# Two-stream transformer block with windowed, linear and full attention plus routed experts

A Trainium2 kernel in raw Bass, and a series of changes to it. Each change is traced through the code, then its result is given.

The kernel handles eight sequences as four pairs, and each pair occupies three 128-token tiles. Stream A runs windowed attention, a linear-attention layer and an MLP, while stream F runs full attention, the router logits and the last layer norm of the previous pair. Each stream has four PSUM banks, and `all_pairs` interleaves their steps in the same order on Tensor, Scalar, Vector and Pool, partly inside a hardware loop. After the pairs, tokens are scattered to expert rows, eight experts run two per turn, and the results are gathered and weighted. Explicit semaphores order the work, with thresholds built by `need` and `need_last` from the turn index.

## The inputs

The reference program's inputs, by name, type and shape:

~~~text
x: float32 [8, 3, 128, 128]
txt: float32 [8, 128, 192]
L0_tok_W: float32 [192, 768]
L0_tok_b: float32 [192]
L0_attn_ln1_g: float32 [192]
L0_attn_ln1_b: float32 [192]
L0_attn_attn_qkv_w: float32 [192, 576]
L0_attn_attn_qkv_b: float32 [576]
L0_attn_attn_proj_w: float32 [192, 192]
L0_attn_attn_proj_b: float32 [192]
L0_attn_ssm_qkv_w: float32 [192, 576]
L0_attn_ssm_qkv_b: float32 [576]
L0_attn_ssm_out_w: float32 [192, 192]
L0_attn_ssm_out_b: float32 [192]
L0_attn_ssm_ln_g: float32 [192]
L0_attn_ssm_ln_b: float32 [192]
L0_attn_out_w: float32 [192, 192]
L0_attn_out_b: float32 [192]
L0_attn_mlp_w1: float32 [192, 768]
L0_attn_mlp_b1: float32 [768]
L0_attn_mlp_w2: float32 [768, 192]
L0_attn_mlp_b2: float32 [192]
L0_attn_lnm_g: float32 [192]
L0_attn_lnm_b: float32 [192]
L0_ffn_ln1_w: float32 [192]
L0_ffn_ln1_b: float32 [192]
L0_ffn_ln2_w: float32 [192]
L0_ffn_ln2_b: float32 [192]
L0_ffn_attn_qkv_w: float32 [192, 576]
L0_ffn_attn_qkv_b: float32 [576]
L0_ffn_attn_proj_w: float32 [192, 192]
L0_ffn_attn_proj_b: float32 [192]
L0_ffn_w_g: float32 [192, 8]
L0_ffn_exp_fc_w: float32 [8, 192, 768]
L0_ffn_exp_fc_b: float32 [8, 1, 768]
L0_ffn_exp_proj_w: float32 [8, 768, 192]
L0_ffn_exp_proj_b: float32 [8, 1, 192]
~~~

## The kernel

This version passes the check below. Parts that the changes do not touch are left out, as marked.

~~~python
from contextlib import ExitStack
from types import SimpleNamespace
import concourse.bass as bass
from concourse import mybir
ALU = mybir.AluOpType
ACT = mybir.ActivationFunctionType
F32 = mybir.dt.float32
BF16 = mybir.dt.bfloat16
I32 = mybir.dt.int32
AX = mybir.AxisListType.X
P = 128
D = 192
HALF = 96
HEADS, HD = 12, 16
GROUPS, GH = 3, 4
BATCH, IMG, TXT = 8, 64, 128
SEQ = IMG + TXT
PAIRS, TILES = BATCH // 2, 3
COLS = 2 * SEQ
TOKENS = BATCH * SEQ
KT = 768 // P
HID = 4 * D
MT = HID // P
WINDOW = 64
EXPERTS = 8
CAP = 2 * 5 * TOKENS // (4 * EXPERTS)
CAP += CAP % 2
SLOT_TILES = 4
SLOTS = CAP // SLOT_TILES
EPS = 1e-5
SCALE = HD ** -0.5
ELU_EPS = 1e-4
DUMP = EXPERTS * CAP
ROWS = DUMP + 2 * TOKENS
W_FULL = SEQ + TXT + TXT
W_WIN = 2 * IMG + TXT + TXT
assert SLOTS <= P and CAP <= 512
TILE_AT = (P, 0, 2 * P)
IMG_COLS = (slice(TXT, SEQ), slice(SEQ, SEQ + IMG))
TXT_COLS = (slice(0, TXT), slice(SEQ + IMG, COLS))
def tile_cols(ap, t):
    return ap[:, TILE_AT[t]:TILE_AT[t] + P]
def seen_by_image(ap, s, kind, at=0):
    if kind == "full":
        return ap[:, s * SEQ - at:(s + 1) * SEQ - at]
    if s == 1:
        return ap[:, SEQ - at:SEQ + 2 * IMG - at]
    return ap[:, 0:2 * TXT].rearrange("p (a b) -> p a b", a=2)[:, :, 0:IMG]
def build(nc, d, out):
    ctx = ExitStack()
    with ctx:
        def sb(name, shape, dt=F32):
            return ctx.enter_context(nc.sbuf_tensor(name, shape, dt))
        SEM, PER = {}, {}
        def sem(name, per=1):
            SEM[name] = ctx.enter_context(nc.semaphore(name))
            PER[name] = per
            return SEM[name]
        def need(eng, name, i, k=None):
            eng.wait_ge(SEM[name], i * PER[name] + (PER[name] if k is None else k))
        def need_last(eng, name, i):
            if isinstance(i, int) and i == 0:
                return
            eng.wait_ge(SEM[name], i * PER[name])
        def apart(eng):
            eng.wait_ge(SEM["setup_pool"], FILLS)
        identf = sb("identf", [P, P])
        identb = sb("identb", [P, P], BF16)
# ... lines 69 to 89 left out
        LN1, LNS, LNM, LNF1, LNF2 = range(5)
        def cut(buf, at, a, b):
            return buf[:, at:at + a * b].rearrange("p (a b) -> p a b", a=a)
        def stream(n):
            c = SimpleNamespace(n=n)
            c.ps = ctx.enter_context(nc.psum_tensor(f"ps_{n}", [P, 4, 512], F32))
# ... lines 96 to 102 left out
                                ("xnT", [HALF + 1, 2, COLS])):
                setattr(c, name, sb(f"{name}_{n}", shape))
            return c
        A, F = stream("a"), stream("f")
        A.kind, F.kind = "win", "full"
        A.w, F.w = "attn", "ffn"
        hA = sb("hA", [P, TILES, D])
        hF = sb("hF", [P, TILES, D])
        xT_in = sb("xT_in", [P, KT, P])
        e_ssm = sb("e_ssm", [P, 2, COLS])
        r_ssm = sb("r_ssm", [P, COLS])
        aoT = sb("aoT", [HALF, 2, COLS])
        uT = sb("uT", [HALF + 1, 2, COLS])
        sohat = sb("sohat", [P, TILES, D])
        x2 = sb("x2", [P, TILES, D])
        hs = sb("hs", [P, TILES, D])
        g_work = sb("g_work", [P, MT * COLS])
        gT = cut(g_work, 0, MT, COLS)
        x1 = sb("x1", [P, TILES, D])
        hx_all = sb("hx_all", [P, PAIRS, TILES, D])
        xh_all = sb("xh_all", [P, PAIRS, TILES, D])
        logits = sb("logits", [P, PAIRS, TILES, EXPERTS])
        def ln(name, src, dst):
            L = SimpleNamespace(name=name, src=src, dst=dst)
            L.st = sb(f"{name}_st", [P, TILES, 6])
            L.mv = sb(f"{name}_mv", [P, TILES, 2])
            L.ve = sb(f"{name}_ve", [P, TILES])
            L.rs = sb(f"{name}_rs", [P, TILES])
            for s, per in (("stats", TILES), ("aggr", TILES), ("var", 1), ("rstd", 1), ("out", TILES)):
                sem(f"{name}_{s}", per)
            return L
        a0 = ln("a0", lambda t: hA[:, t, :], lambda t: A.xln[:, t, :])
        a1 = ln("a1", lambda t: A.xln[:, t, :], lambda t: A.xhat[:, t, :])
# ... lines 136 to 156 left out
        FILLS = 15
        ready = sem("setup_pool")
        loads = ["const", "tok", "attn", "ssm", "mlp", "ffn"]
        LOADED = {n: 0 for n in loads}
        for n in loads:
            sem("ld_" + n)
        xb_dram = nc.dram_tensor("xb_rows", [ROWS, D], F32, kind="Internal").ap()
        ob_dram = nc.dram_tensor("ob_rows", [EXPERTS * CAP, D], F32, kind="Internal").ap()
        zrow = g_work[:, 0:EXPERTS * CAP // P * D // 10]
        R = SimpleNamespace()
        NT = PAIRS * TILES
        for name, shape, dt in (("m", [P, 2, NT], F32), ("eq", [P, NT, EXPERTS], F32),
                                ("cand", [P, NT, EXPERTS], F32), ("mc", [P, NT], F32),
                                ("first", [P, 2, NT, EXPERTS], F32), ("l2", [P, NT, EXPERTS], F32),
                                ("fb", [P, PAIRS, TILES, 2, EXPERTS], BF16), ("dm", [P, NT], F32), ("ex", [P, NT], F32),
                                ("den", [P, NT], F32), ("p", [P, 2, NT], F32),
                                ("base", [P, PAIRS + 1, 2, EXPERTS], F32),
                                ("tot", [P, PAIRS, 2, EXPERTS], F32),
                                ("rank", [P, PAIRS, TILES, 2, EXPERTS], F32),
# ... lines 176 to 210 left out
        f_steps = ([("ln0", 0), ("ln1", 0), ("xT", 0), ("qkv", 0)]
                   + [(s, g) for g in range(GROUPS) for s in ("S", "M", "ST", "PV")]
                   + [("fproj", 0), ("ln2", 0), ("x2T", 0), ("logit", 0)])
        def steps(parts, ia, jf):
            na = len(a_steps) if ia is not None else 0
            nf = len(f_steps) if jf is not None else 0
            turns = sorted([((k + 0.5) / na, 0, k) for k in range(na)] + [((k + 0.5) / nf, 1, k) for k in range(nf)])
            for _, which, k in turns:
                name, g = (a_steps, f_steps)[which][k]
                part = parts.get(("af"[which], name))
                if part:
                    part((ia, jf)[which], g)
        def all_pairs(eng, parts):
            steps(parts, 0, None)
            steps(parts, 1, 0)
            with eng.Fori(1, PAIRS - 1) as j:
                steps(parts, j + 1, j)
            steps(parts, None, PAIRS - 1)
        block = ctx.enter_context(nc.Block())
        def stored(n, j):
            return sum(16 * (2 if m % TILES == 0 else 1) for m in range(n) if m % 2 == j)
        @block.sync
        def _(sp):
            def load(n, dst, src):
                LOADED[n] += 16
                sp.dma_start(dst, src).then_inc(SEM["ld_" + n], 16)
            def a_in(i):
                need_last(sp, "h0_ps", i)
                sp.dma_start(xT_in[:], d.xT[i]).then_inc(SEM["x_in"], 16)
                need_last(sp, "hs", i)
                need_last(sp, "a0_out", i)
                sp.dma_start(hA[:, 1:3, :], d.txt[i]).then_inc(SEM["txt_in"], 16)
# ... lines 243 to 277 left out
            def expert_in(u, j):
                need_last(sp, f"e{j}_fc_ps", u)
                sp.dma_start(w_fc[j][:], d.e_fc[2 * u + j]).then_inc(SEM[f"e{j}_fc_in"], 16)
                need_last(sp, f"e{j}_pj_ps", u)
                sp.dma_start(w_pj[j][:], d.e_pj[2 * u + j]).then_inc(SEM[f"e{j}_pj_in"], 16)
                need_last(sp, f"e{j}_ob", u)
                sp.dma_start(b_pj[j][:], d.e_bpj[2 * u + j].to_broadcast([P, D])).then_inc(SEM[f"e{j}_bp_in"], 16)
            def rows_in(u, j):
                need_last(sp, f"e{j}_xbT_ps", u)
                rows = xb_dram[0:EXPERTS * CAP, :].rearrange("(e t s) n -> e s t n", e=EXPERTS, s=SLOTS)
                sp.dma_start(xb[j], rows[2 * u + j]).then_inc(SEM[f"e{j}_xb_in"], 16)
            def rows_out(u, j):
                need(sp, f"e{j}_ob", u)
                rows = ob_dram.rearrange("(e t s) n -> e s t n", e=EXPERTS, s=SLOTS)
                sp.dma_start(rows[2 * u + j], ob[j]).then_inc(SEM[f"e{j}_st"], 16)
# ... lines 293 to 306 left out
            for n in range(NT):
                p, t = n // TILES, n % TILES
                sp.wait_ge(SEM["yout"], n + 1)
                if t == 0:
                    for b in range(2):
                        sp.dma_start(out[2 * p + b, 0:IMG, :], y_out[b * IMG:(b + 1) * IMG, n % 2, :]).then_inc(ysto[n % 2], 16)
                else:
                    sp.dma_start(out[2 * p + t - 1, IMG:SEQ, :], y_out[:, n % 2, :]).then_inc(ysto[n % 2], 16)
            for j in range(2):
                sp.wait_ge(ysto[j], stored(NT, j))
        @block.tensor
        def _(pe):
            def mm(out_, lhsT, rhs, start=True, stop=True, skip=False):
                return pe.matmul(out_, lhsT, rhs, start=start, stop=stop, skip_group_check=skip)
            def wait_loads(*names):
                for n in names:
                    pe.wait_ge(SEM["ld_" + n], LOADED[n])
# ... lines 324 to 330 left out
            def halves(out_, w, xT, stop=True):
                mm(out_, w(0, HALF), xT(0, HALF), True, False)
                return mm(out_, w(1, HALF + 1), xT(1, HALF + 1), False, stop)
            def a_h0(i, g):
# ... lines 335 to 339 left out
                for k in range(KT):
                    mm(A.ps[:, 0, 0:D], xT_in[:, k, :], w_tok[:, k, :], k == 0, False)
                mm(A.ps[:, 0, 0:D], ones_row[:], b_tok[:], False, True).then_inc(SEM["h0_ps"], 1)
            def xT(c):
                n = c.n
                def part(i, g):
                    if c is A:
                        if isinstance(i, int):
                            wait_loads("const")
                        need(pe, "h0", i)
                    else:
                        need_last(pe, "lg", i)
                    turn(c, c.xhat, f"{n}1_out", f"{n}_xT_ps", i)
                return part
            def qkv(c, w, done, free):
                def part(i, g):
                    if isinstance(i, int):
                        wait_loads(w)
                    if w != "ssm":
                        need(pe, f"{c.n}_xT", i)
                    for m in range(6):
                        free(i, m)
                        j = (m % 2) * GROUPS + m // 2
                        halves(c.ps[:, m % 4, 0:COLS], lambda s, k: w_qk[w][0:k, s, j, :],
                               lambda s, k: c.xnT[0:k, s, :]).then_inc(SEM[done], 1)
                    for t in range(TILES):
                        free(i, 6 + t)
                        halves(c.ps[:, (6 + t) % 4, 0:D], lambda s, k: tile_cols(c.xnT[0:k, s, :], t),
                               lambda s, k: w_v[w][0:k, s, :]).then_inc(SEM[done], 1)
                return part
            def free_soft(c):
                def free(i, m):
                    if m >= 4:
                        need(pe, f"{c.n}_{'qk'[m % 2]}", i, (m - 4) // 2 + 1)
                return free
            def free_ssm(i, m):
                if m == 1 or m == 2:
                    need(pe, "ao", i)
                if m >= 4:
                    need(pe, "s_exp", i, m - 3)
                    need(pe, "s_relu", i, m - 3)
            def S(c):
                n = c.n
                def part(i, g):
                    if g == 0:
                        need(pe, f"{n}_q", i)
                        need(pe, f"{n}_k", i)
                        need(pe, f"{n}_v", i)
                    else:
                        need(pe, f"{n}_OT", i, g)
                    for b in range(GH):
                        mm(c.ps[:, b, 0:448], identb[:], mask[c.kind][:], True, True)
                    for b in range(GH):
                        r = slice(32 * b, 32 * b + HD)
                        q, k = c.qT[r, g, :], c.kT[r, g, :]
                        for s in range(2):
                            mm(c.ps[IMG * s:IMG * (s + 1), b, 0:IMG], q[:, IMG_COLS[s]], k[:, IMG_COLS[s]],
                               False, True, True)
                        for s in range(2):
                            last = mm(c.ps[:, b, IMG + s * SEQ:IMG + (s + 1) * SEQ], q[:, TXT_COLS[s]],
                                      k[:, s * SEQ:(s + 1) * SEQ], False, True, True)
                    last.then_inc(SEM[f"{n}_S_ps"], 1)
                return part
            def M(c):
                n = c.n
                def part(i, g):
                    need(pe, f"{n}_negm", i, 2 * g + 2)
                    for t in range(TILES):
                        last = pe.transpose(tile_cols(c.ps[:, 0, 0:COLS], t), c.negm[:, t, :], identf[:])
                    last.then_inc(SEM[f"{n}_M_ps"], 1)
                return part
            def scoresT(c, rows, kind, i, g, masked):
                w0 = 2 * IMG if kind == "win" else SEQ
                if masked:
# ... lines 414 to 426 left out
            def ST(c):
                n = c.n
                def part(i, g):
                    need(pe, f"{n}_qa", i, g + 1)
                    scoresT(c, HD + 1, c.kind, i, g, True).then_inc(SEM[f"{n}_ST_ps"], 1)
                return part
            def values(c, kind, g):
                w0 = 2 * IMG if kind == "win" else SEQ
                for b in range(GH):
                    h = GH * g + b
                    for s in range(2):
                        o = c.ps[32 * b:32 * b + 32, s, :]
                        r = slice(IMG * s, IMG * s + IMG)
                        mm(o[:, TXT_COLS[s].start - s * SEQ:TXT_COLS[s].stop - s * SEQ], c.V[:, 1 + s, h, :],
                           c.PT[:, b, w0 + s * TXT:w0 + (s + 1) * TXT], True, False, True)
                        last = mm(seen_by_image(o, s, kind, s * SEQ), c.V[r, 0, h, :], c.PT[r, b, 0:w0], False, True, True)
                return last
            def PV(c):
                n = c.n
                def part(i, g):
                    need(pe, f"{n}_PT", i, g + 1)
                    values(c, c.kind, g).then_inc(SEM[f"{n}_PV_ps"], 1)
                return part
            def a_proj(i, g):
                need(pe, "a_OT", i)
                for s in range(2):
                    for k in range(GROUPS):
                        last = mm(A.ps[0:HALF, 1 + s, 0:COLS], w_proj["attn"][:, k, s * HALF:(s + 1) * HALF],
                                  A.OT[:, k, :], k == 0, k == GROUPS - 1)
                    last.then_inc(SEM["ao_ps"], 1)
            def a_sST(i, g):
                if g == 0:
                    need(pe, "s_phi", i)
                    need(pe, "s_v", i)
                else:
                    need(pe, "s_OT", i, g)
                scoresT(A, HD, "full", i, g, False).then_inc(SEM["s_ST_ps"], 1)
            def a_sPV(i, g):
                need(pe, "s_PT", i, g + 1)
                values(A, "full", g).then_inc(SEM["s_PV_ps"], 1)
            def a_so(i, g):
                need(pe, "s_OT", i)
                for t in range(TILES):
                    for k in range(GROUPS):
                        mm(A.ps[:, 1 + t, 0:D], tile_cols(A.OT[:, k, :], t), w_proj["ssm"][:, k, :], k == 0, False)
                    mm(A.ps[:, 1 + t, 0:D], ones_row[:], b_so[:], False, True).then_inc(SEM["so_ps"], 1)
            def a_soT(i, g):
                need(pe, "so_out", i)
                turn(A, sohat, "so_out", "soT_ps", i)
            def a_out(i, g):
                need(pe, "u", i)
                for t in range(TILES):
                    halves(A.ps[:, 1 + t, 0:D], lambda s, k: tile_cols(uT[0:k, s, :], t),
                           lambda s, k: w_out[0:k, s, :]).then_inc(SEM["out_ps"], 1)
            def a_mT(i, g):
                if isinstance(i, int):
                    wait_loads("mlp")
                turn(A, A.xhat, "am_out", "mT_ps", i)
# ... lines 485 to 491 left out
            def a_m2(i, g):
                need(pe, "gelu", i)
                for t in range(TILES):
                    for m in range(MT):
                        last = mm(A.ps[:, t, 0:D], tile_cols(gT[:, m, :], t), w_m2[:, m, :], m == 0, m == MT - 1)
                    last.then_inc(SEM["m2_ps"], 1)
            def f_proj(i, g):
                need(pe, "f_OT", i)
                for t in range(TILES):
                    for k in range(GROUPS):
                        last = mm(F.ps[:, 1 + t, 0:D], tile_cols(F.OT[:, k, :], t), w_proj["ffn"][:, k, :],
                                  k == 0, k == GROUPS - 1)
                    last.then_inc(SEM["fp_ps"], 1)
            def f_x2T(i, g):
                turn(F, F.xhat, "f2_out", "x2T_ps", i)
            def f_logit(i, g):
                need(pe, "x2T", i)
                for t in range(TILES):
                    o = F.ps[:, 2, t * EXPERTS:(t + 1) * EXPERTS]
                    for s in range(2):
                        last = mm(o, tile_cols(F.xnT[0:HALF, s, :], t), w_g[:, s, :], s == 0, s == 1)
                last.then_inc(SEM["lg_ps"], 1)
            all_pairs(pe, {
                ("a", "h0"): a_h0, ("a", "xT"): xT(A), ("a", "qkv"): qkv(A, "attn", "a_qkv_ps", free_soft(A)),
# ... lines 516 to 527 left out
            for s in range(TILES):
                last = mm(A.ps[:, 3, 0:64], onesb[:], R.fb[:, :, s, :, :], s == 0, s == TILES - 1)
            last.then_inc(SEM["rank_ps"], 1)
            def expert(u, j):
                n = f"e{j}_"
                need(pe, n + "xb_in", u)
                if j == 0:
                    need_last(pe, "e1_xbT", u)
                else:
                    need(pe, "e0_xbT", u)
                for s in range(2):
                    for t in range(SLOT_TILES):
                        last = pe.transpose(A.ps[0:HALF, s, t * SLOTS:(t + 1) * SLOTS],
                                            xb[j][:, t, s * HALF:(s + 1) * HALF], identf[0:SLOTS, 0:SLOTS])
                    last.then_inc(SEM[n + "xbT_ps"], 1)
                need(pe, n + "xbT", u)
                need(pe, n + "fc_in", u)
                for m in range(MT):
                    if m >= 4:
                        need(pe, n + "he", u, m - 3)
                    ps = (A.ps[:, 2 + m % 4, :] if m % 4 < 2 else F.ps[:, m % 4 - 2, :])
                    halves(ps[:, 0:CAP], lambda s, k: w_fc[j][0:k, s, m * P:(m + 1) * P],
                           lambda s, k: xbT[j][0:k, s, :]).then_inc(SEM[n + "fc_ps"], 1)
                need(pe, n + "he", u)
                need(pe, n + "pj_in", u)
                if j == 1:
                    need(pe, "e0_ob", u)
                else:
                    need_last(pe, "e1_ob", u)
                for t in range(SLOT_TILES):
                    if t >= 2:
                        need(pe, n + "ob", u, t - 1)
                    for m in range(MT):
                        last = mm(F.ps[0:SLOTS, 2 + t % 2, 0:D], heT[:, m, t * SLOTS:(t + 1) * SLOTS],
                                  w_pj[j][:, m, :], m == 0, m == MT - 1)
                    last.then_inc(SEM[n + "pj_ps"], 1)
            pe.wait_ge(SEM["slots"], 1)
            for j in range(2):
                expert(0, j)
            with pe.Fori(1, EXPERTS // 2) as u:
                for j in range(2):
                    expert(u, j)
        @block.scalar
        def _(act):
            def copy(dst, src):
                return act.activation(dst, src, ACT.Copy)
            def scaled(c, which, ps_name, done, i, dst):
                if isinstance(i, int):
                    act.wait_ge(SEM["ld_const"], LOADED["const"])
# ... lines 577 to 581 left out
            def a_h0(i, g):
                need(act, "h0_ps", i)
                need_last(act, "hs", i)
                need_last(act, "a0_out", i)
                copy(hA[:, 0, :], A.ps[:, 0, 0:D]).then_inc(SEM["h0"], 1)
            def xT(c, which):
                def part(i, g):
                    if c is A:
                        need_last(act, "m1_ps", i)
                    else:
                        need_last(act, "lg_ps", i)
                    scaled(c, which, f"{c.n}_xT_ps", f"{c.n}_xT", i, c.xnT)
                return part
            def qkv(c):
                n = c.n
                def part(i, g):
                    for m in range(3):
                        need(act, f"{n}_qkv_ps", i, 2 * m + 1)
                        copy(c.qT[:, m, :], c.ps[:, (2 * m) % 4, 0:COLS]).then_inc(SEM[f"{n}_q"], 1)
                    for t in range(TILES):
                        need(act, f"{n}_qkv_ps", i, 7 + t)
                        copy(c.V[:, t, :, 0:HD], c.ps[:, (6 + t) % 4, 0:D].rearrange("p (h e) -> p h e", e=HD))\
                            .then_inc(SEM[f"{n}_v"], 1)
# ... lines 605 to 608 left out
                def part(i, g):
                    need(act, f"{n}_ST_ps", i, g + 1)
                    if g:
                        need(act, f"{n}_PV_ps", i, g)
                    act.activation(c.PT[:, :, 0:w], c.ps[:, :, 0:w], ACT.Exp, scale=SCALE)\
                       .then_inc(SEM[f"{n}_PT"], 1)
                return part
            def a_proj(i, g):
                for s in range(2):
                    need(act, "ao_ps", i, s + 1)
                    act.activation(aoT[:, s, :], A.ps[0:HALF, 1 + s, 0:COLS], ACT.Identity,
                                   bias=affine[:, LNS, 1, s:s + 1]).then_inc(SEM["ao"], 1)
            def a_sqkv(i, g):
                for m in range(6):
                    need(act, "s_qkv_ps", i, m + 1)
                    if m >= 2:
                        need(act, "s_phi", i, m - 1)
                    act.activation(e_ssm[:, m % 2, :], A.ps[:, m % 4, 0:COLS], ACT.Exp).then_inc(SEM["s_exp"], 1)
                for t in range(TILES):
                    need(act, "s_qkv_ps", i, 7 + t)
                    copy(A.V[:, t, :, 0:HD], A.ps[:, (6 + t) % 4, 0:D].rearrange("p (h e) -> p h e", e=HD))\
                        .then_inc(SEM["s_v"], 1)
            def a_mT(i, g):
                scaled(A, LNM, "mT_ps", "mT", i, A.xnT)
            def a_m1(i, g):
                if isinstance(i, int):
                    act.wait_ge(SEM["zfill"], 160)
                for m in range(MT):
                    need(act, "m1_ps", i, m + 1)
                    act.activation(gT[:, m, :], A.ps[:, (m + 2) % 4, 0:COLS], ACT.Gelu).then_inc(SEM["gelu"], 1)
            def f_x2T(i, g):
                scaled(F, LNF2, "x2T_ps", "x2T", i, F.xnT)
# ... lines 641 to 645 left out
            act.wait_ge(SEM["dm"], 1)
            act.activation(R.ex[:], R.dm[:], ACT.Exp).then_inc(SEM["exp_d"], 1)
            def expert(u, j):
                n = f"e{j}_"
                for s in range(2):
                    need(act, n + "xbT_ps", u, s + 1)
                    act.activation(xbT[j][0:HALF, s, :], A.ps[0:HALF, s, 0:CAP], ACT.Identity,
                                   bias=affine[:, LNF2, 1, s:s + 1], scale=affine[:, LNF2, 0, s:s + 1])\
                       .then_inc(SEM[n + "xbT"], 1)
                if j == 1:
                    need(act, "e0_pj_ps", u)
                else:
                    need_last(act, "e1_pj_ps", u)
                for m in range(MT):
                    need(act, n + "fc_ps", u, m + 1)
                    ps = (A.ps[:, 2 + m % 4, :] if m % 4 < 2 else F.ps[:, m % 4 - 2, :])
                    act.activation(heT[:, m, :], ps[:, 0:CAP], ACT.Gelu).then_inc(SEM[n + "he"], 1)
            for j in range(2):
                expert(0, j)
            with act.Fori(1, EXPERTS // 2) as u:
                for j in range(2):
                    expert(u, j)
        @block.vector
        def _(dve):
            def norm(L, i):
                for t in range(TILES):
                    dve.bn_stats(L.st[:, t, :], L.src(t)).then_inc(SEM[L.name + "_stats"], 1)
                need(dve, L.name + "_stats", i)
                dve.memset(carrier[:], 0.0)
                for t in range(TILES):
                    dve.bn_aggr(L.mv[:, t, :], L.st[:, t, :]).then_inc(SEM[L.name + "_aggr"], 1)
                need(dve, L.name + "_rstd", i)
                for t in range(TILES):
                    dve.tensor_scalar(L.dst(t), L.src(t), L.mv[:, t, 0:1], L.rs[:, t:t + 1],
                                      ALU.subtract, ALU.mult).then_inc(SEM[L.name + "_out"], 1)
            def a_ln0(i, g):
                need(dve, "h0", i)
                need(dve, "txt_in", i)
                norm(a0, i)
            def a_ln1(i, g):
                need(dve, "a0_out", i)
                norm(a1, i)
            def f_ln0(i, g):
                need(dve, "hF", i)
                norm(f0, i)
            def f_ln1(i, g):
                need(dve, "f0_out", i)
                norm(f1, i)
            def qkv(c):
                n = c.n
                def part(i, g):
                    for m in range(3):
                        need(dve, f"{n}_qkv_ps", i, 2 * m + 2)
                        dve.tensor_copy(c.kT[:, m, :], c.ps[:, (2 * m + 1) % 4, 0:COLS]).then_inc(SEM[f"{n}_k"], 1)
                return part
            def S(c):
                n = c.n
                def part(i, g):
                    need(dve, f"{n}_S_ps", i, g + 1)
                    if g:
                        need(dve, f"{n}_M_ps", i, g)
                    m = c.negm[:].rearrange("p t (h e) -> p h t e", e=32)
                    dve.tensor_reduce(m[:, :, 0, HD], c.ps[:, :, 0:IMG], AX, ALU.max, negate=True)\
                       .then_inc(SEM[f"{n}_negm"], 1)
                    dve.tensor_reduce(m[:, :, 1:3, HD],
                                      c.ps[:, :, IMG:IMG + 2 * SEQ].rearrange("p h (t k) -> p h t k", t=2),
                                      AX, ALU.max, negate=True).then_inc(SEM[f"{n}_negm"], 1)
                return part
            def M(c):
                n = c.n
                def part(i, g):
                    need(dve, f"{n}_M_ps", i, g + 1)
                    dve.tensor_tensor(c.qT[:, g, :], c.ps[:, 0, 0:COLS], c.qT[:, g, :], ALU.add)\
                       .then_inc(SEM[f"{n}_qa"], 1)
                return part
            def divide(c, pre, i, g, eps):
                need(dve, pre + "PV_ps", i, g + 1)
                dve.memset(carrier[:], 0.0)
                rec = c.rec[:].rearrange("p (s k) -> p s k", s=2)
                o = c.ps[:, 0:2, 0:SEQ]
                dve.stream_shuffle(rec, o, [HD] * 32).then_inc(SEM[pre + "shuf"], 1)
                need(dve, pre + "shuf", i, g + 1)
                if eps:
                    dve.tensor_scalar(c.rec[:], c.rec[:], eps, None, ALU.add).then_inc(SEM[pre + "eps"], 1)
                    need(dve, pre + "eps", i, g + 1)
                dve.reciprocal(c.rec[:], c.rec[:]).then_inc(SEM[pre + "rec"], 1)
                need(dve, pre + "rec", i, g + 1)
                dve.tensor_tensor(c.OT[:, g, :].rearrange("p (s k) -> p s k", s=2), o, rec, ALU.mult)\
                   .then_inc(SEM[pre + "OT"], 1)
            def PV(c):
                return lambda i, g: divide(c, c.n + "_", i, g, 0.0)
            def a_sqkv(i, g):
                for m in range(6):
                    dst = (A.qT if m % 2 == 0 else A.kT)[:, m // 2, :]
                    need(dve, "s_exp", i, m + 1)
                    if m:
                        need(dve, "s_phi", i, m)
                    dve.tensor_scalar(r_ssm[:], A.ps[:, m % 4, 0:COLS], 0.0, ELU_EPS, ALU.max, ALU.add)\
                       .then_inc(SEM["s_relu"], 1)
                    need(dve, "s_relu", i, m + 1)
                    dve.scalar_tensor_tensor(out=dst, in0=e_ssm[:, m % 2, :], scalar=1.0, in1=r_ssm[:],
                                             op0=ALU.min, op1=ALU.add).then_inc(SEM["s_phi"], 1)
            def a_sST(i, g):
                need(dve, "s_ST_ps", i, g + 1)
                if g:
                    need(dve, "s_PV_ps", i, g)
                dve.tensor_tensor(A.PT, A.ps[:, :, 0:W_FULL],
                                  keep01[:].unsqueeze(1).to_broadcast([P, GH, W_FULL]), ALU.mult)\
                   .then_inc(SEM["s_PT"], 1)
            def a_sPV(i, g):
                if g == 0:
                    need(dve, "ao", i)
                divide(A, "s_", i, g, 1e-4 / SCALE)
            def a_so(i, g):
                need(dve, "so_ps", i)
                norm(so, i)
            def a_soT(i, g):
                need(dve, "ao", i)
                for s in range(2):
                    need(dve, "soT_ps", i, s + 1)
                    dve.scalar_tensor_tensor(out=uT[0:HALF, s, :], in0=A.ps[0:HALF, s, 0:COLS],
                                             scalar=affine[:, LNS, 0, s:s + 1], in1=aoT[:, s, :],
                                             op0=ALU.mult, op1=ALU.add).then_inc(SEM["u"], 1)
            def a_out(i, g):
                need_last(dve, "hx2", i)
                for t in range(TILES):
                    need(dve, "out_ps", i, t + 1)
                    dve.tensor_tensor(x2[:, t, :], A.ps[:, 1 + t, 0:D], A.xln[:, t, :], ALU.add)\
                       .then_inc(SEM["x2"], 1)
            def a_lnm(i, g):
                need(dve, "x2", i)
                norm(am, i)
# ... lines 778 to 784 left out
            def f_proj(i, g):
                need_last(dve, "hx", i)
                for t in range(TILES):
                    need(dve, "fp_ps", i, t + 1)
                    dve.tensor_tensor(x1[:, t, :], F.ps[:, 1 + t, 0:D], F.xln[:, t, :], ALU.add)\
                       .then_inc(SEM["x1"], 1)
            def f_ln2(i, g):
                need(dve, "x1", i)
                norm(f2, i)
            def f_ln1_guarded(i, g):
                need_last(dve, "xh", i)
                f_ln1(i, g)
            def f_logit(i, g):
                need(dve, "lg_ps", i)
                dve.tensor_copy(logits[:, i, :, :], F.ps[:, 2, 0:TILES * EXPERTS]
                                .rearrange("p (t e) -> p t e", t=TILES)).then_inc(SEM["lg"], 1)
# ... lines 801 to 812 left out
            def link(ins):
                done[0] += 1
                ins.then_inc(SEM["route"], 1)
                dve.wait_ge(SEM["route"], done[0])
# ... lines 817 to 819 left out
            desc_b = desc[:].unsqueeze(1).to_broadcast([P, NT, EXPERTS])
            def per_expert(ap):
                return ap.unsqueeze(2).to_broadcast([P, NT, EXPERTS])
            for k in range(2):
# ... lines 824 to 832 left out
                else:
                    for kk in range(2):
                        last = dve.tensor_copy(R.fb[:, :, :, kk, :],
                                               R.first[:, kk, :, :].rearrange("p (a t) e -> p a t e", t=TILES))
                        if kk == 0:
                            link(last)
                    last.then_inc(SEM["fbcast"], 1)
            dve.tensor_tensor(R.dm[:], R.m[:, 1, :], R.m[:, 0, :], ALU.subtract).then_inc(SEM["dm"], 1)
            dve.wait_ge(SEM["exp_d"], 1)
# ... lines 842 to 875 left out
            dve.tensor_copy(R.sidx[:], R.dumpv[:]).then_inc(SEM["slots"], 1)
            def expert(u, j):
                n = f"e{j}_"
                need(dve, n + "bp_in", u)
                need_last(dve, n + "st", u)
                for t in range(SLOT_TILES):
                    need(dve, n + "pj_ps", u, t + 1)
                    dve.tensor_tensor(ob[j][:, t, :], F.ps[0:SLOTS, 2 + t % 2, 0:D], b_pj[j][0:SLOTS, :], ALU.add)\
                       .then_inc(SEM[n + "ob"], 1)
            for j in range(2):
                expert(0, j)
            with dve.Fori(1, EXPERTS // 2) as u:
                for j in range(2):
                    expert(u, j)
            for n in range(NT):
                p, t = n // TILES, n % TILES
                dve.wait_ge(gat[n % 4], 32 * (n // 4 + 1))
                dve.scalar_tensor_tensor(out=y_mid[:, n % 2, :], in0=g_rows[:, n % 4, 0, :], scalar=R.wgt[:, p, t, 0:1],
                                         in1=hx_all[:, p, t, :], op0=ALU.mult, op1=ALU.add).then_inc(SEM["ymid"], 1)
                dve.wait_ge(SEM["ymid"], n + 1)
                if n >= 2:
                    dve.wait_ge(ysto[n % 2], stored(n, n % 2))
                dve.scalar_tensor_tensor(out=y_out[:, n % 2, :], in0=g_rows[:, n % 4, 1, :], scalar=R.wgt[:, p, t, 1:2],
                                         in1=y_mid[:, n % 2, :], op0=ALU.mult, op1=ALU.add).then_inc(SEM["yout"], 1)
        @block.gpsimd
        def _(pool):
# ... lines 902 to 904 left out
            fills += [(b[HALF:HALF + 1, :, :], 1.0) for b in (A.xnT, F.xnT, uT, xbT[0], xbT[1])]
            pool.memset(zrow, 0.0).then_inc(SEM["zero"], 1)
            pool.wait_ge(SEM["zero"], 1)
            assert len(fills) == FILLS
            for n, (buf, value) in enumerate(fills):
                pool.memset(buf, value).then_inc(ready, 1)
                pool.wait_ge(ready, n + 1)
            def rstd(L):
                def part(i, g):
                    need(pool, L.name + "_aggr", i)
                    pool.tensor_tensor(L.ve[:], L.mv[:, :, 1], eps[:], ALU.add)\
                        .then_inc(SEM[L.name + "_var"], 1)
                    need(pool, L.name + "_var", i)
                    pool.tensor_tensor(L.rs[:], L.ve[:], neghalf[:], ALU.pow).then_inc(SEM[L.name + "_rstd"], 1)
                return part
            def a_lnm(i, g):
                rstd(am)(i, g)
                if isinstance(i, int):
                    pool.wait_ge(SEM["ld_mlp"], LOADED["mlp"])
                need(pool, "x2", i)
                need_last(pool, "hF", i)
                pool.tensor_tensor(hs[:], x2[:], hA[:], ALU.add).then_inc(SEM["hx2"], 1)
                need(pool, "hx2", i)
                pool.tensor_tensor(hs[:], hs[:], b_m2[:].unsqueeze(1).to_broadcast([P, TILES, D]), ALU.add)\
                    .then_inc(SEM["hs"], 1)
            def f_ln2(i, g):
                rstd(f2)(i, g)
                need(pool, "x1", i)
                apart(pool)
                pool.tensor_tensor(hx_all[:, i, :, :], x1[:], hF[:], ALU.add).then_inc(SEM["hx"], 1)
                need(pool, "f2_out", i)
                apart(pool)
                pool.tensor_copy(xh_all[:, i, :, :], F.xhat[:]).then_inc(SEM["xh"], 1)
            all_pairs(pool, {
                ("a", "ln0"): rstd(a0), ("a", "ln1"): rstd(a1), ("a", "so"): rstd(so), ("a", "lnm"): a_lnm,
                ("f", "ln0"): rstd(f0), ("f", "ln1"): rstd(f1), ("f", "ln2"): f_ln2,
            })
            pool.wait_ge(SEM["slots"], 1)
            pool.wait_ge(SEM["xh"], PAIRS)
            pool.wait_ge(SEM["zfill"], 160)
            for n in range(NT):
                p, t = n // TILES, n % TILES
                for k in range(2):
                    pool.indirect_dma_start(out=xb_dram, out_offset=bass.IndirectOffsetOnAxis(ap=R.sidx[:, p, t, k:k + 1], axis=0),
                                            in_=xh_all[:, p, t, :], in_offset=None).then_inc(scat, 16)
            for j in range(2):
                pool.wait_ge(SEM[f"e{j}_st"], 16 * (EXPERTS // 2))
            for n in range(NT):
                p, t = n // TILES, n % TILES
                if n >= 4:
                    pool.wait_ge(SEM["yout"], n - 3)
                for k in range(2):
                    pool.indirect_dma_start(out=g_rows[:, n % 4, k, :], out_offset=None, in_=ob_dram,
                                            in_offset=bass.IndirectOffsetOnAxis(ap=R.gidx[:, p, t, k:k + 1], axis=0))\
                        .then_inc(gat[n % 4], 16)
def constants(np):
    import ml_dtypes
    bf = ml_dtypes.bfloat16
    i_txt, j_txt = np.arange(IMG, SEQ), np.arange(IMG, SEQ)
    c = {}
    pos = np.stack([np.concatenate([np.arange(IMG), SEQ + np.arange(IMG)]),
                    IMG + np.arange(TXT), SEQ + IMG + np.arange(TXT)])
    seq = [np.concatenate([i_txt, np.arange(IMG)]), np.arange(SEQ)]
    for kind, off in (("win", -40960.0), ("full", -1e30)):
        def valid(i, j):
            ok = j <= i
            return ok & (j > i - WINDOW) if kind == "win" else ok
        img_q = np.arange(P)[:, None] % IMG
        txt_q = IMG + np.arange(P)[:, None]
        m = np.concatenate([valid(img_q, np.arange(IMG)[None])] + [valid(txt_q, s[None]) for s in seq], 1)
        c["mask_" + kind] = np.where(m, 0.0, off).astype(bf)
        w0 = 2 * IMG if kind == "win" else SEQ
        t = valid(i_txt[None], j_txt[:, None])
        q0 = seq if kind == "full" else [s[s < 2 * IMG] for s in seq]
        q0 = np.repeat(np.stack(q0), IMG, axis=0)
        mT = np.concatenate([valid(q0, np.arange(P)[:, None] % IMG), t, t], 1)
        c["maskT_" + kind] = np.where(mT, 0.0, off).astype(bf)
        if kind == "full":
            c["keep01"] = mT.astype(np.float32)
    c["identf"] = np.eye(P, dtype=np.float32)
    c["identb"] = np.eye(P).astype(bf)
    c["order"] = np.stack([pos[s][:, None] < pos[t][None] for s in range(TILES) for t in range(TILES)], 1).astype(bf)
    c["desc"] = np.tile(np.arange(EXPERTS, 0, -1, dtype=np.float32), (P, 1))
    c["ebase"] = np.tile(CAP * np.arange(EXPERTS, dtype=np.float32), (P, 1))
    n = np.arange(PAIRS * TILES).reshape(PAIRS, TILES)[None, :, :, None] * P + np.arange(P)[:, None, None, None]
    c["dump_id"] = (DUMP + TOKENS * np.arange(2)[None, None, None, :] + n).astype(np.float32)
    return c
def layout(np, x):
    f = {k: np.asarray(v) for k, v in x.items()}
    z = np.zeros
# ... lines 995 to 1001 left out
    def biased(w, b):
        r = z((HALF + 1, 2, w.shape[1]), np.float32)
        r[0:HALF] = w.reshape(2, HALF, -1).transpose(1, 0, 2)
        r[HALF, 1] = b
        return r
# ... lines 1007 to 1037 left out
def kernel(**inputs):
# ... lines 1039 to 1043 left out
    d = Named({k: nc.dram_tensor(k + "_dram", a.shape, mybir.dt.from_np(a.dtype), kind="ExternalInput").ap()
               for k, a in arrays.items()})
    out = nc.dram_tensor("out_dram", (BATCH, SEQ, D), F32, kind="ExternalOutput").ap()
# ... lines 1047 to 1050 left out
~~~

## The check

Each version is built for the chip and then run in the instruction-level simulator with its race detector on. The run must end, and the outputs must be finite and agree with the reference within bounds. A version can fail by a data race (a PSUM bank conflict among them), a semaphore race, a deadlock, NaN or inf, wrong values, a read of memory that it has not written, or a refusal by the build. The simulator fills memory that was never written with NaN and refuses most reads of bytes that still belong to an earlier tile.

## Change 1, to the kernel above

~~~diff
--- before.py
+++ after.py
@@ -40,11 +40,11 @@
 TXT_COLS = (slice(0, TXT), slice(SEQ + IMG, COLS))
 def tile_cols(ap, t):
     return ap[:, TILE_AT[t]:TILE_AT[t] + P]
-def seen_by_image(ap, s, kind, at=0):
+def seen_by_image(ap, s, kind):
     if kind == "full":
-        return ap[:, s * SEQ - at:(s + 1) * SEQ - at]
+        return ap[:, s * SEQ:(s + 1) * SEQ]
     if s == 1:
-        return ap[:, SEQ - at:SEQ + 2 * IMG - at]
+        return ap[:, SEQ:SEQ + 2 * IMG]
     return ap[:, 0:2 * TXT].rearrange("p (a b) -> p a b", a=2)[:, :, 0:IMG]
 def build(nc, d, out):
     ctx = ExitStack()
@@ -109,7 +109,7 @@
         hA = sb("hA", [P, TILES, D])
         hF = sb("hF", [P, TILES, D])
         xT_in = sb("xT_in", [P, KT, P])
-        e_ssm = sb("e_ssm", [P, 2, COLS])
+        e_ssm = sb("e_ssm", [P, COLS])
         r_ssm = sb("r_ssm", [P, COLS])
         aoT = sb("aoT", [HALF, 2, COLS])
         uT = sb("uT", [HALF + 1, 2, COLS])
@@ -222,8 +222,7 @@
                     part((ia, jf)[which], g)
         def all_pairs(eng, parts):
             steps(parts, 0, None)
-            steps(parts, 1, 0)
-            with eng.Fori(1, PAIRS - 1) as j:
+            with eng.Fori(0, PAIRS - 1) as j:
                 steps(parts, j + 1, j)
             steps(parts, None, PAIRS - 1)
         block = ctx.enter_context(nc.Block())
@@ -434,12 +433,12 @@
                 w0 = 2 * IMG if kind == "win" else SEQ
                 for b in range(GH):
                     h = GH * g + b
+                    o = c.ps[32 * b:32 * b + 32, 0, :]
                     for s in range(2):
-                        o = c.ps[32 * b:32 * b + 32, s, :]
                         r = slice(IMG * s, IMG * s + IMG)
-                        mm(o[:, TXT_COLS[s].start - s * SEQ:TXT_COLS[s].stop - s * SEQ], c.V[:, 1 + s, h, :],
+                        mm(o[:, TXT_COLS[s]], c.V[:, 1 + s, h, :],
                            c.PT[:, b, w0 + s * TXT:w0 + (s + 1) * TXT], True, False, True)
-                        last = mm(seen_by_image(o, s, kind, s * SEQ), c.V[r, 0, h, :], c.PT[r, b, 0:w0], False, True, True)
+                        last = mm(seen_by_image(o, s, kind), c.V[r, 0, h, :], c.PT[r, b, 0:w0], False, True, True)
                 return last
             def PV(c):
                 n = c.n
@@ -562,9 +561,7 @@
                                   w_pj[j][:, m, :], m == 0, m == MT - 1)
                     last.then_inc(SEM[n + "pj_ps"], 1)
             pe.wait_ge(SEM["slots"], 1)
-            for j in range(2):
-                expert(0, j)
-            with pe.Fori(1, EXPERTS // 2) as u:
+            with pe.Fori(0, EXPERTS // 2) as u:
                 for j in range(2):
                     expert(u, j)
         @block.scalar
@@ -621,9 +618,9 @@
             def a_sqkv(i, g):
                 for m in range(6):
                     need(act, "s_qkv_ps", i, m + 1)
-                    if m >= 2:
-                        need(act, "s_phi", i, m - 1)
-                    act.activation(e_ssm[:, m % 2, :], A.ps[:, m % 4, 0:COLS], ACT.Exp).then_inc(SEM["s_exp"], 1)
+                    if m:
+                        need(act, "s_phi", i, m)
+                    act.activation(e_ssm[:], A.ps[:, m % 4, 0:COLS], ACT.Exp).then_inc(SEM["s_exp"], 1)
                 for t in range(TILES):
                     need(act, "s_qkv_ps", i, 7 + t)
                     copy(A.V[:, t, :, 0:HD], A.ps[:, (6 + t) % 4, 0:D].rearrange("p (h e) -> p h e", e=HD))\
@@ -660,9 +657,7 @@
                     need(act, n + "fc_ps", u, m + 1)
                     ps = (A.ps[:, 2 + m % 4, :] if m % 4 < 2 else F.ps[:, m % 4 - 2, :])
                     act.activation(heT[:, m, :], ps[:, 0:CAP], ACT.Gelu).then_inc(SEM[n + "he"], 1)
-            for j in range(2):
-                expert(0, j)
-            with act.Fori(1, EXPERTS // 2) as u:
+            with act.Fori(0, EXPERTS // 2) as u:
                 for j in range(2):
                     expert(u, j)
         @block.vector
@@ -721,29 +716,28 @@
             def divide(c, pre, i, g, eps):
                 need(dve, pre + "PV_ps", i, g + 1)
                 dve.memset(carrier[:], 0.0)
-                rec = c.rec[:].rearrange("p (s k) -> p s k", s=2)
-                o = c.ps[:, 0:2, 0:SEQ]
-                dve.stream_shuffle(rec, o, [HD] * 32).then_inc(SEM[pre + "shuf"], 1)
+                dve.stream_shuffle(c.rec[:], c.ps[:, 0, 0:COLS], [HD] * 32).then_inc(SEM[pre + "shuf"], 1)
                 need(dve, pre + "shuf", i, g + 1)
                 if eps:
                     dve.tensor_scalar(c.rec[:], c.rec[:], eps, None, ALU.add).then_inc(SEM[pre + "eps"], 1)
                     need(dve, pre + "eps", i, g + 1)
                 dve.reciprocal(c.rec[:], c.rec[:]).then_inc(SEM[pre + "rec"], 1)
                 need(dve, pre + "rec", i, g + 1)
-                dve.tensor_tensor(c.OT[:, g, :].rearrange("p (s k) -> p s k", s=2), o, rec, ALU.mult)\
+                dve.tensor_tensor(c.OT[:, g, :], c.ps[:, 0, 0:COLS], c.rec[:], ALU.mult)\
                    .then_inc(SEM[pre + "OT"], 1)
             def PV(c):
                 return lambda i, g: divide(c, c.n + "_", i, g, 0.0)
             def a_sqkv(i, g):
                 for m in range(6):
                     dst = (A.qT if m % 2 == 0 else A.kT)[:, m // 2, :]
-                    need(dve, "s_exp", i, m + 1)
+                    need(dve, "s_qkv_ps", i, m + 1)
                     if m:
                         need(dve, "s_phi", i, m)
                     dve.tensor_scalar(r_ssm[:], A.ps[:, m % 4, 0:COLS], 0.0, ELU_EPS, ALU.max, ALU.add)\
                        .then_inc(SEM["s_relu"], 1)
                     need(dve, "s_relu", i, m + 1)
-                    dve.scalar_tensor_tensor(out=dst, in0=e_ssm[:, m % 2, :], scalar=1.0, in1=r_ssm[:],
+                    need(dve, "s_exp", i, m + 1)
+                    dve.scalar_tensor_tensor(out=dst, in0=e_ssm[:], scalar=1.0, in1=r_ssm[:],
                                              op0=ALU.min, op1=ALU.add).then_inc(SEM["s_phi"], 1)
             def a_sST(i, g):
                 need(dve, "s_ST_ps", i, g + 1)
@@ -882,9 +876,7 @@
                     need(dve, n + "pj_ps", u, t + 1)
                     dve.tensor_tensor(ob[j][:, t, :], F.ps[0:SLOTS, 2 + t % 2, 0:D], b_pj[j][0:SLOTS, :], ALU.add)\
                        .then_inc(SEM[n + "ob"], 1)
-            for j in range(2):
-                expert(0, j)
-            with dve.Fori(1, EXPERTS // 2) as u:
+            with dve.Fori(0, EXPERTS // 2) as u:
                 for j in range(2):
                     expert(u, j)
             for n in range(NT):
~~~

The change packs both sequences' PV output into bank 0, makes `e_ssm` single-slot, moves Vector's `s_exp` wait later, and starts the peeled loops at zero. Two things are to be checked: whether `values` keeps sequence 0's sums intact when sequence 1's `start=True` matmul writes that bank, and whether the `s_qkv_ps`, `s_exp` and `s_phi` waits order every conflicting access to `e_ssm` and `A.ps[:, m % 4]`.

`values` now binds `o = c.ps[32 * b:32 * b + 32, 0, :]` for both sequences. Sequence 0 owns columns 0 to 191 and sequence 1 columns 192 to 383. The start matmul of `s == 1` clears written-bits, not data, and sequence 0's group is already finished, so no sum is overwritten. The row tiles differ, however: the image matmul reads `c.V[r, 0, h, :]` at partitions 0 to 63 for `s == 0` and 64 to 127 for `s == 1`. Both write bank 0 on one quadrant with no wait between them. The Trainium skill's PSUM page says that such writes from different row tiles collide unless software synchronises them. Head 0 of stream A's window attention meets this.

`e_ssm` itself is ordered: Scalar waits for `s_phi` before each overwrite after a pair's first, a later pair's first write follows Tensor's wait for `s_phi` in the previous pair's `a_sST`, and Vector waits for `s_exp` before reading it. `A.ps[:, m % 4]` is not: Exp and `tensor_scalar` both start on `s_qkv_ps` and `s_phi`, so two engines may read one bank together. That second fault comes later: `free_ssm` makes Tensor wait for `ao` among these projections, so `a_proj`, with its wait for attention's `a_OT`, must precede them on Tensor.

Verdict: it fails with a data race.

Result: the version failed with a data race.

~~~text
PsumBankConflict: PSUM bank conflict (core 0): PE WRITE(ps_a) and the earlier PE WRITE(ps_a) both use PSUM bank 0, partitions 0-31, and nothing orders them: the earlier instruction is PE instruction #76 and engine PE is only synchronized with PE instructions through #74. PSUM collision: two Tensor Engine matmuls from different row tiles (stationary operands at SBUF partitions 0 and 64, tiling mode 64x32) write the same PSUM bank quadrant (partitions 0-31 and 0-31) without ordering. The PE array runs different row tiles of one tiling mode concurrently; on trn2 this is NRT error 1004 (PSUM_COLLISION) at 4 or more fp32 columns per matmul and silently wrong sums at 1-2 columns. Order the two with a semaphore wait, or put them on different banks. (neuron-cc's scheduler fences such pairs, in a pass concourse does not run; Tile serializes the accesses to each PSUM bank.)
[cut]
~~~

## Change 2, to the kernel above

~~~diff
--- before.py
+++ after.py
@@ -222,8 +222,7 @@
                     part((ia, jf)[which], g)
         def all_pairs(eng, parts):
             steps(parts, 0, None)
-            steps(parts, 1, 0)
-            with eng.Fori(1, PAIRS - 1) as j:
+            with eng.Fori(0, PAIRS - 1) as j:
                 steps(parts, j + 1, j)
             steps(parts, None, PAIRS - 1)
         block = ctx.enter_context(nc.Block())
@@ -562,9 +561,7 @@
                                   w_pj[j][:, m, :], m == 0, m == MT - 1)
                     last.then_inc(SEM[n + "pj_ps"], 1)
             pe.wait_ge(SEM["slots"], 1)
-            for j in range(2):
-                expert(0, j)
-            with pe.Fori(1, EXPERTS // 2) as u:
+            with pe.Fori(0, EXPERTS // 2) as u:
                 for j in range(2):
                     expert(u, j)
         @block.scalar
@@ -660,9 +657,7 @@
                     need(act, n + "fc_ps", u, m + 1)
                     ps = (A.ps[:, 2 + m % 4, :] if m % 4 < 2 else F.ps[:, m % 4 - 2, :])
                     act.activation(heT[:, m, :], ps[:, 0:CAP], ACT.Gelu).then_inc(SEM[n + "he"], 1)
-            for j in range(2):
-                expert(0, j)
-            with act.Fori(1, EXPERTS // 2) as u:
+            with act.Fori(0, EXPERTS // 2) as u:
                 for j in range(2):
                     expert(u, j)
         @block.vector
@@ -730,7 +725,7 @@
                     need(dve, pre + "eps", i, g + 1)
                 dve.reciprocal(c.rec[:], c.rec[:]).then_inc(SEM[pre + "rec"], 1)
                 need(dve, pre + "rec", i, g + 1)
-                dve.tensor_tensor(c.OT[:, g, :].rearrange("p (s k) -> p s k", s=2), o, rec, ALU.mult)\
+                dve.tensor_tensor(c.OT[:, g, :], c.ps[:, 0, 0:COLS], c.rec[:], ALU.mult)\
                    .then_inc(SEM[pre + "OT"], 1)
             def PV(c):
                 return lambda i, g: divide(c, c.n + "_", i, g, 0.0)
@@ -882,9 +877,7 @@
                     need(dve, n + "pj_ps", u, t + 1)
                     dve.tensor_tensor(ob[j][:, t, :], F.ps[0:SLOTS, 2 + t % 2, 0:D], b_pj[j][0:SLOTS, :], ALU.add)\
                        .then_inc(SEM[n + "ob"], 1)
-            for j in range(2):
-                expert(0, j)
-            with dve.Fori(1, EXPERTS // 2) as u:
+            with dve.Fori(0, EXPERTS // 2) as u:
                 for j in range(2):
                     expert(u, j)
             for n in range(NT):
~~~

The change starts the pair loop and the expert loops at zero instead of peeling the first turn, and rewrites the operands of the final multiply in `divide`. Two things are to be checked: whether `c.ps[:, 0, 0:COLS]` covers the columns where `values` writes both sequences, and whether the first `ffn` pair is ordered after `ld_ffn` when its index is a loop variable.

`values` uses `o = c.ps[32 * b:32 * b + 32, s, :]` and subtracts `s * SEQ`, so sequence 0 lands in bank 0 and sequence 1 in bank 1, each in columns 0 to 191. `stream_shuffle` still reads both banks. The new multiply reads `c.ps[:, 0, 0:COLS]`, so sequence 1 takes bank 0, columns 192 to 383, which PV never writes.

Those columns still hold the transposed scores of the group's first head, `b` = 0, that Exp read. In stream F, `maskT_full` has -1e30 in columns 192 to 319 wherever the key follows the query. For sequence 1's image columns, 192 to 255, that covers every partition from 64 up. `F.OT` receives about -1e30 divided by a softmax sum of at most 64 terms, `f_proj` carries it into `x1`, and `bn_stats` of `f2` squares it beyond float32. Stream A's offset, -40960, stays finite there.

With `j` a loop variable, `isinstance(i, int)` is false, so `qkv` builds no `wait_loads(w)` in that turn. The printed lines show no other Tensor wait for `ld_ffn` before it, but the overflow does not hang on that order: PV sums never reach those columns.

Verdict: it produces NaN or inf.

Result: the version produced NaN or inf.

~~~text
NonfiniteError: f2_st has 128 nonfinite elements, 16.666666666666664%
~~~

## Change 3, to the kernel above

This one passes the check and is taken as given; later changes start from it.

~~~diff
--- before.py
+++ after.py
@@ -123,7 +123,7 @@
         xh_all = sb("xh_all", [P, PAIRS, TILES, D])
         logits = sb("logits", [P, PAIRS, TILES, EXPERTS])
         def ln(name, src, dst):
-            L = SimpleNamespace(name=name, src=src, dst=dst)
+            L = Named(name=name, src=src, dst=dst)
             L.st = sb(f"{name}_st", [P, TILES, 6])
             L.mv = sb(f"{name}_mv", [P, TILES, 2])
             L.ve = sb(f"{name}_ve", [P, TILES])
@@ -222,8 +222,7 @@
                     part((ia, jf)[which], g)
         def all_pairs(eng, parts):
             steps(parts, 0, None)
-            steps(parts, 1, 0)
-            with eng.Fori(1, PAIRS - 1) as j:
+            with eng.Fori(0, PAIRS - 1) as j:
                 steps(parts, j + 1, j)
             steps(parts, None, PAIRS - 1)
         block = ctx.enter_context(nc.Block())
@@ -562,9 +561,7 @@
                                   w_pj[j][:, m, :], m == 0, m == MT - 1)
                     last.then_inc(SEM[n + "pj_ps"], 1)
             pe.wait_ge(SEM["slots"], 1)
-            for j in range(2):
-                expert(0, j)
-            with pe.Fori(1, EXPERTS // 2) as u:
+            with pe.Fori(0, EXPERTS // 2) as u:
                 for j in range(2):
                     expert(u, j)
         @block.scalar
@@ -660,9 +657,7 @@
                     need(act, n + "fc_ps", u, m + 1)
                     ps = (A.ps[:, 2 + m % 4, :] if m % 4 < 2 else F.ps[:, m % 4 - 2, :])
                     act.activation(heT[:, m, :], ps[:, 0:CAP], ACT.Gelu).then_inc(SEM[n + "he"], 1)
-            for j in range(2):
-                expert(0, j)
-            with act.Fori(1, EXPERTS // 2) as u:
+            with act.Fori(0, EXPERTS // 2) as u:
                 for j in range(2):
                     expert(u, j)
         @block.vector
@@ -882,9 +877,7 @@
                     need(dve, n + "pj_ps", u, t + 1)
                     dve.tensor_tensor(ob[j][:, t, :], F.ps[0:SLOTS, 2 + t % 2, 0:D], b_pj[j][0:SLOTS, :], ALU.add)\
                        .then_inc(SEM[n + "ob"], 1)
-            for j in range(2):
-                expert(0, j)
-            with dve.Fori(1, EXPERTS // 2) as u:
+            with dve.Fori(0, EXPERTS // 2) as u:
                 for j in range(2):
                     expert(u, j)
             for n in range(NT):
~~~

## Change 4, on top of change 3

~~~diff
--- before.py
+++ after.py
@@ -123,7 +123,7 @@
         xh_all = sb("xh_all", [P, PAIRS, TILES, D])
         logits = sb("logits", [P, PAIRS, TILES, EXPERTS])
         def ln(name, src, dst):
-            L = Named(name=name, src=src, dst=dst)
+            L = SimpleNamespace(name=name, src=src, dst=dst)
             L.st = sb(f"{name}_st", [P, TILES, 6])
             L.mv = sb(f"{name}_mv", [P, TILES, 2])
             L.ve = sb(f"{name}_ve", [P, TILES])
@@ -905,7 +905,7 @@
             def rstd(L):
                 def part(i, g):
                     need(pool, L.name + "_aggr", i)
-                    pool.tensor_tensor(L.ve[:], L.mv[:, :, 1], eps[:], ALU.add)\
+                    pool.tensor_scalar(L.ve[:], L.mv[:, :, 1], EPS, None, ALU.add)\
                         .then_inc(SEM[L.name + "_var"], 1)
                     need(pool, L.name + "_var", i)
                     pool.tensor_tensor(L.rs[:], L.ve[:], neghalf[:], ALU.pow).then_inc(SEM[L.name + "_rstd"], 1)
@@ -923,10 +923,8 @@
             def f_ln2(i, g):
                 rstd(f2)(i, g)
                 need(pool, "x1", i)
-                apart(pool)
                 pool.tensor_tensor(hx_all[:, i, :, :], x1[:], hF[:], ALU.add).then_inc(SEM["hx"], 1)
                 need(pool, "f2_out", i)
-                apart(pool)
                 pool.tensor_copy(xh_all[:, i, :, :], F.xhat[:]).then_inc(SEM["xh"], 1)
             all_pairs(pool, {
                 ("a", "ln0"): rstd(a0), ("a", "ln1"): rstd(a1), ("a", "so"): rstd(so), ("a", "lnm"): a_lnm,
@@ -957,20 +955,18 @@
     c = {}
     pos = np.stack([np.concatenate([np.arange(IMG), SEQ + np.arange(IMG)]),
                     IMG + np.arange(TXT), SEQ + IMG + np.arange(TXT)])
-    seq = [np.concatenate([i_txt, np.arange(IMG)]), np.arange(SEQ)]
     for kind, off in (("win", -40960.0), ("full", -1e30)):
         def valid(i, j):
             ok = j <= i
             return ok & (j > i - WINDOW) if kind == "win" else ok
         img_q = np.arange(P)[:, None] % IMG
         txt_q = IMG + np.arange(P)[:, None]
-        m = np.concatenate([valid(img_q, np.arange(IMG)[None])] + [valid(txt_q, s[None]) for s in seq], 1)
+        m = np.concatenate([valid(img_q, np.arange(IMG)[None]), valid(txt_q, np.arange(SEQ)[None]),
+                            valid(txt_q, np.arange(SEQ)[None])], 1)
         c["mask_" + kind] = np.where(m, 0.0, off).astype(bf)
         w0 = 2 * IMG if kind == "win" else SEQ
         t = valid(i_txt[None], j_txt[:, None])
-        q0 = seq if kind == "full" else [s[s < 2 * IMG] for s in seq]
-        q0 = np.repeat(np.stack(q0), IMG, axis=0)
-        mT = np.concatenate([valid(q0, np.arange(P)[:, None] % IMG), t, t], 1)
+        mT = np.concatenate([valid(np.arange(w0)[None], np.arange(P)[:, None] % IMG), t, t], 1)
         c["maskT_" + kind] = np.where(mT, 0.0, off).astype(bf)
         if kind == "full":
             c["keep01"] = mT.astype(np.float32)
~~~

The change restores `SimpleNamespace` in `ln`, adds `EPS` as an immediate in `rstd`, removes two `apart` waits from `f_ln2`, and builds the masks with both sequences in natural order. Two things are to be checked: whether the mask columns match the token order given by `IMG_COLS` and `TXT_COLS` for each sequence, and whether `f_ln2` is fully ordered by its `x1` and `f2_out` waits.

Sequence 0 stores text first: `TXT_COLS[0]` is 0 to 127 and `IMG_COLS[0]` is 128 to 191. For the window case, `seen_by_image` sends `c.PT` columns 0 to 63 to text columns and 64 to 127 to columns 128 to 191, which are image queries 0 to 63. The new `mT` numbers those columns with `np.arange(w0)`, so image query 63 is masked as position 127. `valid` then asks j > 63, and image keys end at 63: all 64 get -40960.

The maximum from `S` still covers that query's true keys, so the Exp argument is at most -40960 * `SCALE`, or -10240, and every weight is 0. The text matmul does not touch column 191. Its denominator is 0, `PV` passes `eps` as 0.0, and `dve.reciprocal(c.rec[:], c.rec[:])` yields inf in stream A's `rec` for all four heads.

`apart` waits for `setup_pool` at `FILLS`, a count Pool already awaited during its fills. `x1` and `f2_out` order the reads of `x1` and `F.xhat`, and Vector awaited `hF` in `f_ln0` before producing `x1`. That place holds.

Verdict: it produces NaN or inf.

Result: the version produced NaN or inf.

~~~text
NonfiniteError: rec_a has 128 nonfinite elements, 0.26041666666666663%
~~~

## Change 5, on top of change 3

~~~diff
--- before.py
+++ after.py
@@ -123,7 +123,7 @@
         xh_all = sb("xh_all", [P, PAIRS, TILES, D])
         logits = sb("logits", [P, PAIRS, TILES, EXPERTS])
         def ln(name, src, dst):
-            L = Named(name=name, src=src, dst=dst)
+            L = SimpleNamespace(name=name, src=src, dst=dst)
             L.st = sb(f"{name}_st", [P, TILES, 6])
             L.mv = sb(f"{name}_mv", [P, TILES, 2])
             L.ve = sb(f"{name}_ve", [P, TILES])
@@ -877,7 +877,9 @@
                     need(dve, n + "pj_ps", u, t + 1)
                     dve.tensor_tensor(ob[j][:, t, :], F.ps[0:SLOTS, 2 + t % 2, 0:D], b_pj[j][0:SLOTS, :], ALU.add)\
                        .then_inc(SEM[n + "ob"], 1)
-            with dve.Fori(0, EXPERTS // 2) as u:
+            for j in range(2):
+                expert(0, j)
+            with dve.Fori(1, EXPERTS // 2) as u:
                 for j in range(2):
                     expert(u, j)
             for n in range(NT):
~~~

The change restores `SimpleNamespace` in `ln` and peels the first expert turn out of the loop on the vector engine alone. Two things are to be checked: whether Vector's peeled turn and loop together give the `e0_ob` and `e1_ob` counts that the other engines' unpeeled loops wait for, and whether the peeled turn may write `ob[j]` with no wait on `e0_st` or `e1_st`.

Each call of Vector's `expert` increments `e{j}_ob` once per `t`, so 4 times. The peeled turn calls it for `j` 0 and 1 at index 0, and `dve.Fori(1, EXPERTS // 2)` adds turns 1, 2 and 3. Each semaphore therefore reaches 16 in the same order as four loop turns give. Tensor's `need(pe, n + "ob", u, t - 1)` and `need(pe, "e0_ob", u)`, and Sync's wait in `rows_out`, count increments and do not depend on how Vector's loop is written. Vector's own `pj_ps` thresholds are 1 to 4 in the peeled turn and continue from turn 1.

`need_last(dve, n + "st", u)` returns without a wait for integer 0. In the version it starts from, the same turn waits for 0 * 16, which is met on arrival, so no ordering is lost. `rows_out` reads `ob[j]` only after that turn's `e{j}_ob`, so no store from it precedes the peeled writes. At turn u the loop waits for 16 * u, the full landing of the previous store. `SimpleNamespace` takes the keywords and later fields directly.

Verdict: it passes the check.

Result: the version passed the check.
